# A change to a kernel

A Trainium2 kernel in Tile for eight cores. Each change is traced through the code before it is run; then its result is given, and at the end why.

## The inputs

From the reference program:

~~~python
kernel_name = 'mk_metaformer_d1_conv_nchw2048_r4_f9501d'
_drawn_inputs = setup_float32
def setup_float32(seed: int=0):
    np.random.seed(seed)
    _w = jnp.asarray
    def _rec_inputs():
        import jax
        import jax.numpy as jnp
        _gk = jax.random.key(0)
        x = -0.0003929 + 0.9999 * jax.random.normal(jax.random.fold_in(_gk, 1), (4, 512, 16, 32), jnp.float32)
        return x
    x = _rec_inputs()
    def _L0_conv_setup():
        import jax, jax.numpy as jnp
        import numpy as np
        B, L, H, D = (4, 512, 16, 32)
        KERNEL_SIZES = (3, 7, 15)
        C = H * D
        def _causal_dwconv(x_flat, w):
            k = w.shape[-1]
            return jax.lax.conv_general_dilated(x_flat, w, window_strides=(1,), padding=[(k - 1, 0)], dimension_numbers=('NCH', 'OIH', 'NCH'), feature_group_count=x_flat.shape[1])
        key = jax.random.key(0)
        k0, k1, k2, k3, k4 = jax.random.split(key, 5)
        x = jax.random.normal(k0, (B, L, H, D), dtype=jnp.float32)
        w3 = jax.random.normal(k1, (C, 1, 3), dtype=jnp.float32) * 0.02
        w7 = jax.random.normal(k2, (C, 1, 7), dtype=jnp.float32) * 0.02
        w15 = jax.random.normal(k3, (C, 1, 15), dtype=jnp.float32) * 0.02
        bound = 1.0 / np.sqrt(3 * D)
        w_mix = jax.random.uniform(k4, (D, 3 * D), dtype=jnp.float32, minval=-bound, maxval=bound)
        return {'x': x, 'w3': w3, 'w7': w7, 'w15': w15, 'w_mix': w_mix}
    _L0_conv_all = _L0_conv_setup()
    _L0_conv_in = {k: v for k, v in _L0_conv_all.items() if k in ('w3', 'w7', 'w15', 'w_mix')}
    del _L0_conv_all
    def _L0_ffn_setup():
        import jax, jax.numpy as jnp
        import numpy as np
        NUM_EXPERTS = 8
        TOP_K = 2
        FFN_DIM = 512
        HIDDEN_DIM = 1024
        key = jax.random.key(0)
        k0, k1, k2, k3, k4 = jax.random.split(key, 5)
        scale = 0.02
        return {'hidden_states': jax.random.normal(k0, (2, 256, FFN_DIM), dtype=jnp.float32), 'gate_w': jax.random.normal(k1, (NUM_EXPERTS, FFN_DIM), dtype=jnp.float32) * scale, 'w1': jax.random.normal(k2, (NUM_EXPERTS, FFN_DIM, HIDDEN_DIM), dtype=jnp.float32) * scale, 'w2': jax.random.normal(k3, (NUM_EXPERTS, HIDDEN_DIM, FFN_DIM), dtype=jnp.float32) * scale, 'w3': jax.random.normal(k4, (NUM_EXPERTS, FFN_DIM, HIDDEN_DIM), dtype=jnp.float32) * scale}
    _L0_ffn_all = _L0_ffn_setup()
    _L0_ffn_in = {k: v for k, v in _L0_ffn_all.items() if k in ('gate_w', 'w1', 'w2', 'w3')}
    del _L0_ffn_all
    return {'x': x, 'L0_conv_w3': _L0_conv_in['w3'], 'L0_conv_w7': _L0_conv_in['w7'], 'L0_conv_w15': _L0_conv_in['w15'], 'L0_conv_w_mix': _L0_conv_in['w_mix'], 'L0_ffn_gate_w': _L0_ffn_in['gate_w'], 'L0_ffn_w1': _L0_ffn_in['w1'], 'L0_ffn_w2': _L0_ffn_in['w2'], 'L0_ffn_w3': _L0_ffn_in['w3']}
def setup_float32(seed=0):
    import zlib
    import numpy as np
    out = dict(_drawn_inputs(seed))
    spreads = {}
    factors = {'L0_conv_w3': 4.47, 'L0_conv_w7': 3.127}
    for name, (base, spread) in spreads.items():
        noise = np.random.default_rng([zlib.crc32(name.encode()), seed]).standard_normal(out[name].shape)
        drawn = base * np.exp(spread * noise) if base else spread * noise
        out[name] = jnp.asarray(drawn.astype(out[name].dtype))
    for name, factor in factors.items():
        out[name] = (out[name] * factor).astype(out[name].dtype)
    return out
def setup_inputs():
    return {k: jnp.asarray(v).astype(jnp.bfloat16) for k, v in setup_float32(0).items()}
~~~

## The kernel

This version passes the check below.

~~~python
import concourse.bass as bass
from concourse import mybir
from concourse.libnrt import PhysicalAddress, get_dma_mask_from_physical
from concourse.replica_groups import logical_to_physical_core_id
F32 = mybir.dt.float32
BF = mybir.dt.bfloat16
I32 = mybir.dt.int32
ALU = mybir.AluOpType
ACT = mybir.ActivationFunctionType
ET = mybir.EngineType
C = 96
NCAP = 608
HALF = NCAP // 2
NB = NCAP + C
GROUPS = [list(range(8))]
SEGS = [
    [(slice(0, 160), slice(0, 160)), (slice(416, 512), slice(160, 256))],
    [(slice(160, 416), slice(0, 256))],
]
KS = [7] * 5 + [15] * 3
START0 = [(96 * i) % 512 for i in range(5)] + [(96 * h) % 512 for h in (13, 14, 15)]
START1 = [(96 * (i + 5)) % 512 for i in range(5)] + [(96 * h) % 512 for h in (10, 11, 12)]
def input_shard_spec():
    e8 = ("core_a", "core_b", "hbm")
    return {
        "x": (("core_a", "core_b"), None, None, None),
        "L0_ffn_w1": (e8, None, None),
        "L0_ffn_w2": (e8, None, None),
        "L0_ffn_w3": (e8, None, None),
    }
def kernel(tc, ins, outs):
    nc = tc.nc
    out = outs[0]
    x = ins["x"][0].rearrange("(u v) h d -> u v (h d)", v=4)
    wc3 = ins["L0_conv_w3"].rearrange("c o k -> c (o k)")
    wc7 = ins["L0_conv_w7"].rearrange("c o k -> c (o k)")
    wc15 = ins["L0_conv_w15"].rearrange("c o k -> c (o k)")
    w_mix = ins["L0_conv_w_mix"][:, :]
    gate_w = ins["L0_ffn_gate_w"][:, :]
    w1d = ins["L0_ffn_w1"][0].rearrange("(u v) h -> u v h", v=4)
    w3d = ins["L0_ffn_w3"][0].rearrange("(u v) h -> u v h", v=4)
    w2d = ins["L0_ffn_w2"][0].rearrange("(j k) f -> k j f", k=128)
    with (
        nc.allow_non_contiguous_dma("small layout loads"),
        nc.allow_low_precision("bf16 operands, fp32 accumulation"),
        tc.sbuf_pool(name="sb", bufs=1) as sb,
        tc.sbuf_pool(name="sgp", bufs=4) as sgp,
        tc.psum_pool(name="ps", bufs=8) as ps,
    ):
        def bank(name):
            return ps.tile([128, 512], F32, name=name, tag="bank")
        cnt_r = sb.tile([1, 8], F32, name="cnt_r")
        rx = [sb.tile([128, 8, C], BF, name=f"rx{k}") for k in range(4)]
        yr = [sb.tile([C, 8, 128], BF, name=f"yr{v}") for v in range(4)]
        gall = [sb.tile([128, 4, 512], BF, name=f"gall{v}") for v in range(4)]
        with tc.collective(
            replica_groups=GROUPS,
            shared_outs=[cnt_r[:]] + [t[:] for t in rx + yr + gall],
            sems=14,
        ) as cc, tc.manual_schedule(engines={ET.PE, ET.Activation, ET.DVE, ET.SP, ET.Pool}):
            s_cnt, s_x, s_y, s_g, s_l = cc.sems[0], cc.sems[1:5], cc.sems[5:9], cc.sems[9:13], cc.sems[13]
            V, S, G, T = nc.vector, nc.scalar, nc.gpsimd, nc.tensor
            pid = nc.partition_id()
            par = pid % 2
            def lin(a0, a1):
                return a0 + par * (a1 - a0) if a1 >= a0 else a0 - par * (a0 - a1)
            xt = sb.tile([128, 4, 576], BF, name="xt")
            xw = sb.tile([128, 8, 4, 96], BF, name="xw")
            xres = sb.tile([128, 4, 256], BF, name="xres")
            wtsA = sb.tile([96, 10, 7], BF, name="wtsA")
            wtsB = sb.tile([96, 6, 15], BF, name="wtsB")
            wmx = sb.tile([32, 96], BF, name="wmx")
            gws = sb.tile([8, 512], BF, name="gws")
            w1 = sb.tile([128, 4, 1024], BF, name="w1")
            w3 = sb.tile([128, 4, 1024], BF, name="w3")
            w2 = sb.tile([128, 8, 512], BF, name="w2")
            warm = sb.tile([128, 512], BF, name="warm")
            V.memset(wtsA[:], 0.0)
            V.memset(wtsB[:], 0.0)
            V.memset(warm[:], 0.0)
            nc.sync.dma_start(out=xt[:, :, 64:576], in_=x)
            S.dma_start(out=wtsA[:, 6:10, :], in_=wc7[64:448].rearrange("(h m) k -> m h k", m=96))
            nc.sync.dma_start(out=wmx[:], in_=w_mix)
            S.dma_start(out=wtsA[32:96, 5, :], in_=wc7[0:64])
            nc.sync.dma_start(out=wtsA[:, 0:5, 4:7], in_=wc3[0:480].rearrange("(h m) k -> m h k", m=96))
            nc.sync.dma_start(out=wtsA[0:32, 5, 4:7], in_=wc3[480:512])
            S.dma_start(out=wtsB[:, 1:6, :], in_=wc15[32:512].rearrange("(h m) k -> m h k", m=96))
            nc.sync.dma_start(out=wtsB[0:64, 0, 8:15], in_=wc7[448:512])
            nc.sync.dma_start(out=wtsB[64:96, 0, :], in_=wc15[0:32])
            nc.sync.dma_start(out=gws[:], in_=gate_w)
            for hh in range(2):
                nc.sync.dma_start(out=w1[:, :, hh * 512:(hh + 1) * 512], in_=w1d[:, :, hh * 512:(hh + 1) * 512])
                nc.sync.dma_start(out=w3[:, :, hh * 512:(hh + 1) * 512], in_=w3d[:, :, hh * 512:(hh + 1) * 512])
            nc.sync.dma_start(out=w2[:], in_=w2d)
            ident = sb.tile([128, 128], BF, name="ident")
            G.memset(ident[:], 0.0)
            G.affine_select(out=ident[:], in_=ident[:], compare_op=ALU.not_equal, fill=1.0,
                            base=0, pattern=[[-1, 128]], channel_multiplier=1)
            ones = sb.tile([128, 128], BF, name="ones")
            V.memset(ones[:], 1.0)
            eps6 = sb.tile([128, 1], F32, name="eps6")
            V.memset(eps6[:], 1e-6)
            mhalf = sb.tile([128, 1], F32, name="mhalf")
            V.memset(mhalf[:], -0.5)
            scr = sb.tile([128, 1], F32, name="scr")
            S.activation(out=scr[:], in_=eps6[:], func=ACT.Sqrt)
            wA = sb.tile([96, 5, 13, 32], BF, name="wA")
            wB = sb.tile([96, 3, 21, 32], BF, name="wB")
            for w, K in ((wA, 7), (wB, 15)):
                V.memset(w[:, :, 0:3, :], 0.0)
                V.memset(w[:, :, K + 3:K + 6, :], 0.0)
            xn = sb.tile([96, 8, 4, 132], BF, name="xn")
            V.memset(xn[:, :, :, 0:4], 0.0)
            one8 = sb.tile([1, 8], F32, name="one8")
            V.memset(one8[:], 1.0)
            tri = sb.tile([128, 128], BF, name="tri")
            io_i = sb.tile([128, C], I32, name="io_i")
            iota = sb.tile([128, C], BF, name="iota")
            G.iota(io_i[:], pattern=[[1, C]], base=1, channel_multiplier=0)
            def heat(n, cols=512):
                pwarm = bank("pwarm")
                for _ in range(n):
                    T.matmul(pwarm[:, 0:cols], lhsT=warm[:, 0:128], rhs=warm[:, 0:cols], start=True, stop=True)
            heat(8)
            def window(i, eng):
                base, step = (64 + 96 * i, 32) if i < 5 else (288 + 96 * (i - 5), 288)
                src = xt[:, :, bass.ds(base - par * step, 96)]
                (eng.copy if eng is S else eng.tensor_copy)(xw[:, i], src)
            wmT = sb.tile([96, 32], BF, name="wmT")
            def small_weights():
                pw = bank("pw")
                T.matmul(pw[0:96, 0:32], lhsT=wmx[:, :], rhs=ident[0:32, 0:32], start=True, stop=True)
                V.tensor_copy(wmT[:], pw[0:96, 0:32])
            def build_w(eng, i):
                if i < 5:
                    src, w, j, K = wtsA[:, bass.ds(lin(i, i + 5), 1), :], wA, i, 7
                else:
                    src, w, j, K = wtsB[:, bass.ds(lin(i - 2, i - 5), 1), :], wB, i - 5, 15
                eng.tensor_tensor(
                    out=w[:, j, 3:3 + K, :],
                    in0=src.rearrange("p o k -> p (o k)").unsqueeze(2).to_broadcast([96, K, 32]),
                    in1=wmT[:].unsqueeze(1).to_broadcast([96, K, 32]), op=ALU.mult)
            q = sb.tile([96, 8], F32, name="q")
            vr = sb.tile([96, 8], F32, name="vr")
            sd = sb.tile([96, 8], F32, name="sd")
            rs = sb.tile([96, 8], F32, name="rs")
            nm = sb.tile([96, 8], F32, name="nm")
            st = sb.tile([96, 8, 6], F32, name="st")
            mv = sb.tile([96, 8, 2], F32, name="mv")
            junk = sb.tile([128, 512], BF, name="junk")
            pts = {}
            grams = {}
            POS = {1: 0, 2: 1, 0: 2, 3: 3, 4: 4, 5: 5, 6: 6, 7: 7}
            SLOT = {p: i for i, p in POS.items()}
            def win(i, l_low):
                return xw[:, i, l_low, :]
            def gram(sl):
                pg = bank("pgram")
                for p in range(sl.start, sl.stop):
                    i, k = SLOT[p], p - sl.start
                    for vv in range(4):
                        T.matmul(pg[0:96, k * 96:(k + 1) * 96], lhsT=win(i, vv), rhs=win(i, vv),
                                 start=vv == 0, stop=vv == 3)
                    for vv in range(4):
                        T.matmul(pg[0:96, 400 + k:401 + k], lhsT=win(i, vv), rhs=ones[:, 0:1],
                                 start=vv == 0, stop=vv == 3)
                grams[sl.start] = pg
            def transp(i):
                pt = bank("pt")
                for vv in range(4):
                    T.matmul(pt[0:96, vv * 128:(vv + 1) * 128], lhsT=win(i, 3 - vv), rhs=ident[:],
                             start=True, stop=True)
                pts[i] = pt
            def bn(p):
                V.bn_stats(st[:, p, :], pts[SLOT[p]][0:96, :])
            def bn2(p):
                V.bn_aggr(mv[:, p, :], st[:, p, :])
                S.activation(out=sd[:, p:p + 1], in_=mv[:, p, 1:2], func=ACT.Sqrt, bias=eps6[0:96, :])
            def bn3(p):
                V.reciprocal(rs[:, p:p + 1], sd[:, p:p + 1])
                V.scalar_tensor_tensor(out=nm[:, p:p + 1], in0=mv[:, p, 0:1], scalar=-1.0, in1=rs[:, p:p + 1],
                                       op0=ALU.mult, op1=ALU.mult)
            def stats(sl):
                pg = grams[sl.start]
                n = sl.stop - sl.start
                ss = nm[:, sl]
                V.tensor_scalar(ss, pg[0:96, 400:400 + n], -1.0 / 512, None, op0=ALU.mult)
                for k in range(n):
                    V.scalar_tensor_tensor(out=junk[0:96, 0:96], in0=pg[0:96, k * 96:(k + 1) * 96], scalar=1.0,
                                           in1=ident[0:96, 0:96], op0=ALU.mult, op1=ALU.mult,
                                           accum_out=q[:, sl.start + k:sl.start + k + 1])
                    if k == 0:
                        V.scalar_tensor_tensor(out=vr[:, sl], in0=ss, scalar=-512.0, in1=ss,
                                               op0=ALU.mult, op1=ALU.mult)
                V.tensor_tensor(out=vr[:, sl], in0=vr[:, sl], in1=q[:, sl], op=ALU.add)
                V.tensor_scalar(vr[:, sl], vr[:, sl], 0.0, None, op0=ALU.max)
                S.activation(out=sd[:, sl], in_=vr[:, sl], func=ACT.Sqrt, bias=eps6[0:96, :], scale=1.0 / 512)
            def stats2(sl):
                V.reciprocal(rs[:, sl], sd[:, sl])
                V.tensor_tensor(out=nm[:, sl], in0=nm[:, sl], in1=rs[:, sl], op=ALU.mult)
            def evict(i, eng):
                src = pts[i][0:96, :].rearrange("p (v u) -> p v u", v=4)
                p = POS[i]
                if eng is S:
                    S.activation(out=xn[:, i, :, 4:132], in_=src, func=ACT.Identity,
                                 bias=nm[:, p:p + 1], scale=rs[:, p:p + 1])
                else:
                    V.tensor_scalar(xn[:, i, :, 4:132], src, rs[:, p:p + 1], nm[:, p:p + 1],
                                    op0=ALU.mult, op1=ALU.add)
            gA, gB = slice(2, 5), slice(5, 8)
            window(1, V)
            window(2, S)
            window(3, V)
            window(4, S)
            G.tensor_copy(xt[:, :, 0:64], xt[:, :, 512:576])
            window(0, G)
            window(5, G)
            small_weights()
            for i in (1, 2, 0, 3, 4):
                build_w(G, i)
            for i in range(5, 8):
                build_w(G, i)
            transp(1)
            transp(2)
            transp(3)
            transp(4)
            gram(gA)
            transp(0)
            bn(0)
            bn2(0)
            bn(1)
            bn3(0)
            bn2(1)
            evict(1, S)
            window(6, S)
            window(7, V)
            stats(gA)
            bn3(1)
            evict(2, S)
            stats2(gA)
            evict(0, V)
            evict(3, S)
            evict(4, S)
            x1 = sb.tile([128, 4, 256], BF, name="x1")
            cps = [None, None]
            def conv(i):
                b = i // 4
                if cps[b] is None:
                    cps[b] = bank("cp")
                cp = cps[b]
                K = KS[i]
                w = wA[:, i] if i < 5 else wB[:, i - 5]
                wf = w.rearrange("p k d -> p (k d)")
                offs = list(range(-(K - 1), 4))
                for o in offs:
                    ph, du = o % 4, o // 4
                    st0 = o + K - 1
                    T.matmul(cp[:, (i % 4) * 128:(i % 4 + 1) * 128],
                             lhsT=xn[:, i, 3 - ph, 4 + du:132 + du],
                             rhs=wf[:, st0 * 32:st0 * 32 + 128],
                             start=o == offs[0], stop=o == offs[-1])
            def resid(b, s0, s1):
                cpv = cps[b][:].rearrange("p (s v d) -> p v s d", s=4, v=4)
                c = slice(b * 128 + s0 * 32, b * 128 + s1 * 32)
                V.tensor_tensor(
                    out=x1[:, :, c].rearrange("p v (s d) -> p v s d", d=32),
                    in0=cpv[:, :, s0:s1, :],
                    in1=xres[:, ::-1, c].rearrange("p v (s d) -> p v s d", d=32),
                    op=ALU.add)
            G.tensor_copy(xres[:, :, 0:160], xt[:, :, bass.ds(64 + par * 160, 160)])
            G.tensor_copy(xres[:, :, 160:256], xt[:, :, bass.ds(480 - par * 96, 96)])
            conv(1)
            gram(gB)
            stats(gB)
            transp(5)
            stats2(gB)
            conv(2)
            transp(6)
            conv(0)
            transp(7)
            conv(3)
            evict(5, S)
            evict(6, V)
            evict(7, S)
            S.activation(out=scr[:], in_=eps6[:], func=ACT.Silu)
            resid(0, 0, 4)
            gwT = sb.tile([128, 4, 9], BF, name="gwT")
            ngs = sb.tile([128, 8], F32, name="ngs")
            V.memset(gwT[:, :, 8:9], 1.0)
            pg = bank("pg")
            g4 = gws[:].rearrange("e (u v) -> e v u", v=4)
            for vv in range(4):
                T.matmul(pg[:, vv * 8:(vv + 1) * 8], lhsT=g4[:, 3 - vv, :], rhs=ident[0:8, 0:8],
                         start=True, stop=True)
            V.tensor_copy(gwT[:, :, 0:8], pg[:, 0:32].rearrange("p (v e) -> p v e", v=4))
            conv(4)
            for vv in range(4):
                T.matmul(pg[:, 40:48], lhsT=ones[:], rhs=gwT[:, vv, 0:8], start=vv == 0, stop=vv == 3)
            V.tensor_scalar(ngs[:], pg[:, 40:48], -1.0 / 512, None, op0=ALU.mult)
            G.affine_select(out=tri[:], in_=ones[:], compare_op=ALU.is_gt, fill=0.0,
                            base=0, pattern=[[1, 128]], channel_multiplier=-1)
            V.tensor_copy(iota[:], io_i[:])
            xc = [sb.tile([128, NB], BF, name=f"xc{k}") for k in range(4)]
            for k in range(4):
                G.memset(xc[k][:], 0.0)
            y = sb.tile([128, 4, NB], BF, name="y")
            G.memset(y[:, :, NCAP:NB], 0.0)
            tn = sb.tile([128, 2, 512], BF, name="tn")
            z = sb.tile([128, 2, 8], F32, name="z")
            mx = sb.tile([128, 2, 8], F32, name="mx")
            mask = sb.tile([128, 2, 8], BF, name="mask")
            pm = sb.tile([128, 2, 8], F32, name="pm")
            sm = sb.tile([128, 2], F32, name="sm")
            ssq = sb.tile([128, 2], F32, name="ssq")
            v2 = sb.tile([128, 2], F32, name="v2")
            rs2 = sb.tile([128, 2], F32, name="rs2")
            nm2 = sb.tile([128, 2], F32, name="nm2")
            P = sb.tile([128, 2, 8, C], BF, name="P")
            pTs, pps = [None, None], [None, None]
            pl = bank("pl")
            def logits(t):
                tk = slice(t * 128, (t + 1) * 128)
                for vv in range(4):
                    T.matmul(pl[:, t * 16:t * 16 + 9], lhsT=x1[:, vv, tk], rhs=gwT[:, vv, :],
                             start=vv == 0, stop=vv == 3)
            pG = bank("pG")
            def tokT(t):
                tk = slice(t * 128, (t + 1) * 128)
                for vv in range(4):
                    T.matmul(pG[:, tk], lhsT=x1[:, vv, tk], rhs=x1[:, vv, tk], start=vv == 0, stop=vv == 3)
                pTs[t] = bank("pT")
                for vv in range(4):
                    T.matmul(pTs[t][:, vv * 128:(vv + 1) * 128], lhsT=x1[:, vv, tk], rhs=ident[:],
                             start=True, stop=True)
            def route(t):
                c = slice(t, t + 1)
                V.tensor_copy(sm[:, c], pl[:, t * 16 + 8:t * 16 + 9])
                V.scalar_tensor_tensor(out=z[:, t, :], in0=ngs[:], scalar=sm[:, c],
                                       in1=pl[:, t * 16:t * 16 + 8], op0=ALU.mult, op1=ALU.add)
                V.scalar_tensor_tensor(out=v2[:, c], in0=sm[:, c], scalar=-1.0 / 512 ** 2, in1=sm[:, c],
                                       op0=ALU.mult, op1=ALU.mult)
                V.max(out=mx[:, t, :], in_=z[:, t, :])
                V.tensor_scalar(nm2[:, c], sm[:, c], -1.0 / 512, None, op0=ALU.mult)
                V.tensor_scalar(mask[:, t, :], z[:, t, :], mx[:, t, 1:2], None, op0=ALU.is_ge)
            def lnstat(t):
                c = slice(t, t + 1)
                V.scalar_tensor_tensor(out=junk[:, 0:128], in0=pG[:, t * 128:(t + 1) * 128], scalar=1.0 / 512,
                                       in1=ident[:], op0=ALU.mult, op1=ALU.mult, accum_out=ssq[:, c])
                V.tensor_scalar(v2[:, c], v2[:, c], ssq[:, c], 0.0, op0=ALU.add, op1=ALU.max)
            def lnstat2(t):
                c = slice(t, t + 1)
                V.tensor_scalar(v2[:, c], v2[:, c], 1e-5, None, op0=ALU.add)
                G.tensor_tensor(out=rs2[:, c], in0=v2[:, c], in1=mhalf[:], op=ALU.pow)
                G.tensor_tensor(out=nm2[:, c], in0=nm2[:, c], in1=rs2[:, c], op=ALU.mult)
            def lnapply(t):
                c = slice(t, t + 1)
                S.activation(out=tn[:, t, 0:256], in_=pTs[t][:, 0:256],
                             func=ACT.Identity, bias=nm2[:, c], scale=rs2[:, c])
                V.tensor_scalar(tn[:, t, 256:512], pTs[t][:, 256:512], rs2[:, c], nm2[:, c],
                                op0=ALU.mult, op1=ALU.add)
            def place_mm(t):
                pps[t] = bank("pp")
                T.matmul(pps[t][:, 0:8], lhsT=tri[:], rhs=mask[:, t, :], start=True, stop=t == 0)
                if t == 1:
                    T.matmul(pps[t][:, 0:8], lhsT=ones[:], rhs=mask[:, 0, :], start=False, stop=True)
                    for tt in range(2):
                        T.matmul(pps[t][:, 8:16], lhsT=ones[:], rhs=mask[:, tt, :], start=tt == 0, stop=tt == 1)
            cnt = sb.tile([1, 8], F32, name="cnt")
            def place(t):
                V.scalar_tensor_tensor(out=pm[:, t, :], in0=pps[t][:, 0:8], scalar=1.0, in1=mask[:, t, :],
                                       op0=ALU.add, op1=ALU.mult)
            def place2(t):
                V.tensor_tensor(out=P[:, t], in0=iota[:].unsqueeze(1).to_broadcast([128, 8, C]),
                                in1=pm[:, t, :].unsqueeze(2).to_broadcast([128, 8, C]), op=ALU.is_equal)
            logits(0)
            tokT(0)
            conv(5)
            route(0)
            lnstat(0)
            place_mm(0)
            place(0)
            lnstat2(0)
            conv(6)
            place2(0)
            lnapply(0)
            resid(1, 0, 2)
            conv(7)
            resid(1, 2, 3)
            resid(1, 3, 4)
            heat(2)
            logits(1)
            tokT(1)
            route(1)
            heat(2)
            place_mm(1)
            lnstat(1)
            place(1)
            lnstat2(1)
            V.tensor_copy(cnt[:], pps[1][0:1, 8:16])
            place2(1)
            lnapply(1)
            inc = cc.remote_dma_broadcast_einops(cnt_r[:], cnt[:], remote_sem=s_cnt, rearrange="R p S -> S p R")
            cc.wait_inc(s_cnt, inc, acquire=[cnt_r[:]])
            xs = [sb.tile([128, 8, C], BF, name=f"xs{k}") for k in range(4)]
            pds = {}
            def disp_mm(vv, hh, t):
                if t == 0:
                    pds[vv, hh] = bank("pd")
                T.matmul(pds[vv, hh][:, 0:4 * C], lhsT=tn[:, t, vv * 128:(vv + 1) * 128],
                         rhs=P[:, t, 4 * hh:4 * hh + 4, :].rearrange("p e s -> p (e s)"),
                         start=t == 0, stop=t == 1)
            def disp_ev(vv):
                for hh in range(2):
                    o = xs[vv][:, 4 * hh:4 * hh + 4, :]
                    i_ = pds[vv, hh][:, 0:4 * C].rearrange("p (e s) -> p e s", e=4)
                    if hh == 0:
                        V.tensor_copy(o, i_)
                    else:
                        S.copy(o, i_)
                inc = cc.remote_dma_broadcast_einops(rx[vv][:], xs[vv][:], remote_sem=s_x[vv],
                                                     rearrange="R p S s -> S p R s")
                cc.wait_inc(s_x[vv], inc, acquire=[rx[vv][:]])
            for vv in range(2):
                for hh in range(2):
                    disp_mm(vv, hh, 0)
            heat(3)
            for vv in range(2):
                for hh in range(2):
                    disp_mm(vv, hh, 1)
                disp_ev(vv)
            for hh in range(2):
                disp_mm(2, hh, 0)
                disp_mm(2, hh, 1)
            disp_ev(2)
            csum = sb.tile([1, 8], F32, name="csum")
            V.tensor_tensor_scan(out=csum[:], data0=one8[:], data1=cnt_r[:], initial=0.0,
                                 op0=ALU.mult, op1=ALU.add)
            offi = sb.tile([1, 8], I32, name="offi")
            V.tensor_scalar(offi[:], csum[:], float(NCAP), None, op0=ALU.min)
            for hh in range(2):
                disp_mm(3, hh, 0)
                disp_mm(3, hh, 1)
            disp_ev(3)
            offs = [0]
            for c in (slice(0, 4), slice(4, 8)):
                offs += nc.values_load_multi_w_load_instructions(
                    offi[0:1, c], engines=(ET.DVE, ET.PE), min_val=0, max_val=NCAP,
                    skip_runtime_bounds_check_because="clamped to NCAP")[1]
            zs = sb.tile([128, 2], F32, name="zs")
            hrs = sb.tile([128, 2], F32, name="hrs")
            gm = sb.tile([128, 2, 8], F32, name="gm")
            G.tensor_tensor(out=zs[:], in0=mx[:, :, 0], in1=mx[:, :, 1], op=ALU.add)
            G.tensor_scalar(hrs[:], rs2[:], 0.5, None, op0=ALU.mult)
            G.tensor_scalar(gm[:], z[:], 2.0, None, op0=ALU.mult)
            G.tensor_tensor(out=gm[:], in0=gm[:], in1=zs[:].unsqueeze(2).to_broadcast([128, 2, 8]), op=ALU.subtract)
            for t in range(2):
                S.activation(out=gm[:, t, :], in_=gm[:, t, :], func=ACT.Tanh, scale=hrs[:, t:t + 1])
            G.tensor_scalar(gm[:], gm[:], 0.5, 0.5, op0=ALU.mult, op1=ALU.add)
            Pg = sb.tile([128, 2, 8, C], BF, name="Pg")
            for t in range(2):
                G.tensor_tensor(out=Pg[:, t], in0=P[:, t], in1=gm[:, t, :].unsqueeze(2).to_broadcast([128, 8, C]),
                                op=ALU.mult)
            for vv in range(4):
                for r in range(8):
                    V.tensor_copy(xc[vv][:, bass.ds(offs[r], C)], rx[vv][:, r])
            heat(8)
            PgT = sb.tile([C, 8, 256], BF, name="PgT")
            for e2 in range(4):
                pq = bank("pq")
                for k in range(4):
                    e, t = 2 * e2 + k // 2, k % 2
                    T.matmul(pq[0:C, k * 128:(k + 1) * 128], lhsT=Pg[:, t, e, :], rhs=ident[:],
                             start=True, stop=True)
                S.copy(PgT[:, 2 * e2:2 * e2 + 2, :].rearrange("p e t -> p (e t)"), pq[0:C, :])
            hT = sb.tile([128, 8, NCAP], BF, name="hT")
            ph = {}
            def ffn_in(j, hh, vs):
                cs = slice(hh * HALF, (hh + 1) * HALF)
                if vs[0] == 0:
                    ph[j, hh] = (bank("p1"), bank("p3"))
                for pt_, w in zip(ph[j, hh], (w1, w3)):
                    for vv in vs:
                        T.matmul(pt_[:, 0:HALF], lhsT=w[:, 3 - vv, j * 128:(j + 1) * 128],
                                 rhs=xc[vv][:, cs], start=vv == 0, stop=vv == 3)
                if vs[-1] == 3:
                    p1, p3 = ph[j, hh]
                    sg = sgp.tile([128, HALF], BF, name="sg", tag="sg")
                    S.activation(out=sg[:], in_=p1[:, 0:HALF], func=ACT.Silu)
                    V.tensor_tensor(out=hT[:, j, cs], in0=sg[:], in1=p3[:, 0:HALF], op=ALU.mult)
            for vv in range(4):
                for j in range(2):
                    for hh in range(2):
                        ffn_in(j, hh, (vv,))
            for j in range(2, 8):
                for hh in range(2):
                    ffn_in(j, hh, (0, 1, 2, 3))
            w2v = w2[:].rearrange("k j (u v) -> k j v u", v=4)
            def ffn_out(vv, hh):
                cs = slice(hh * HALF, (hh + 1) * HALF)
                py = bank("py")
                for j in range(8):
                    T.matmul(py[:, 0:HALF], lhsT=w2v[:, j, 3 - vv, :], rhs=hT[:, j, cs],
                             start=j == 0, stop=j == 7)
                if hh == 0:
                    V.tensor_copy(y[:, vv, cs], py[:, 0:HALF])
                else:
                    S.copy(y[:, vv, cs], py[:, 0:HALF])
            def send_back(vv):
                ys = sb.tile([C, 8, 128], BF, name=f"ys{vv}")
                for r4 in range(2):
                    pr = bank("pr")
                    for k in range(4):
                        r = 4 * r4 + k
                        T.matmul(pr[0:C, k * 128:(k + 1) * 128], lhsT=y[:, vv, bass.ds(offs[r], C)],
                                 rhs=ident[:], start=True, stop=True)
                    o = ys[:, 4 * r4:4 * r4 + 4, :].rearrange("p r u -> p (r u)")
                    if r4 == 0:
                        V.tensor_copy(o, pr[0:C, :])
                    else:
                        S.copy(o, pr[0:C, :])
                inc = cc.remote_dma_broadcast_einops(yr[vv][:], ys[:], remote_sem=s_y[vv],
                                                     rearrange="R p S u -> S p R u")
                cc.wait_inc(s_y[vv], inc, acquire=[yr[vv][:]])
            obs = {}
            def combine(vv):
                pc = bank("pc")
                for e in range(8):
                    T.matmul(pc[:, 0:256], lhsT=yr[vv][:, e, :], rhs=PgT[:, e, :], start=e == 0, stop=e == 7)
                ob = obs[vv] = sb.tile([128, 256], BF, name=f"ob{vv}")
                V.tensor_tensor(out=ob[:], in0=pc[:, 0:256], in1=x1[:, vv, :], op=ALU.add)
            def gather(vv, done):
                ob = obs[vv]
                ov = out.rearrange("b (u v) h d -> v u b (h d)", v=4)[3 - vv]
                for arm in tc.SwitchCoreId([ET.Pool, ET.SP]):
                    rank = arm.logical % 8
                    dst = logical_to_physical_core_id(arm.logical - rank, arm.node_id_4)
                    to = PhysicalAddress.from_phys(dst, node_id=arm.node_id_4)
                    mask_ = get_dma_mask_from_physical(arm.pa.phys, dst)
                    for c, o in SEGS[rank % 2]:
                        cc.remote_dma(gall[vv][:, rank // 2, c], ob[:, o], remote_sem=s_g[vv],
                                      local_sem=s_l, pid=to.pnc, routing_id=to.rid, dma_engine_mask=mask_)
                    if rank == 0:
                        inc = 0
                        for r in range(8):
                            src = logical_to_physical_core_id(arm.logical + r, arm.node_id_4)
                            inc += len(SEGS[r % 2]) * get_dma_mask_from_physical(src, dst).bit_count()
                        cc.wait_inc(s_g[vv], inc, acquire=[gall[vv][:]])
                        for b in (0, 2):
                            nc.sync.dma_start(out=ov[:, b:b + 2], in_=gall[vv][:, b:b + 2])
                    if done:
                        cc.wait_inc(s_l, 4 * len(SEGS[rank % 2]) * mask_.bit_count(),
                                    acquire_for_writing=[o[:] for o in obs.values()], block_collective=True)
            ffn_out(0, 0)
            ffn_out(0, 1)
            ffn_out(1, 0)
            send_back(0)
            ffn_out(1, 1)
            ffn_out(2, 0)
            send_back(1)
            ffn_out(2, 1)
            ffn_out(3, 0)
            send_back(2)
            combine(0)
            gather(0, False)
            ffn_out(3, 1)
            combine(1)
            send_back(3)
            gather(1, False)
            combine(2)
            gather(2, False)
            combine(3)
            gather(3, True)
~~~

## The check

Each version is built for the chip and then run in the instruction-level simulator with its race detector on. The run must end, and the outputs must be finite and agree with the reference within bounds. A version can fail by a data race, a semaphore race, a deadlock, NaN or inf, wrong values, a read of memory that it has not written, or a refusal by the build. The simulator fills memory that was never written with NaN and refuses most reads of bytes that still belong to an earlier tile. Tile gives a tile its slot at its first write; tiles of one tag take their slots in the order in which the code first writes them, while other ready work may be reordered; a deadlock over slots is found when the kernel is built.

## Change 1, to the kernel above

~~~diff
--- before.py
+++ after.py
@@ -56,14 +56,10 @@
         with tc.collective(
             replica_groups=GROUPS,
             shared_outs=[cnt_r[:]] + [t[:] for t in rx + yr + gall],
-            sems=14,
+            sems=15,
         ) as cc, tc.manual_schedule(engines={ET.PE, ET.Activation, ET.DVE, ET.SP, ET.Pool}):
-            s_cnt, s_x, s_y, s_g, s_l = cc.sems[0], cc.sems[1:5], cc.sems[5:9], cc.sems[9:13], cc.sems[13]
+            s_cnt, s_x, s_y, s_g, s_l, s_ly = cc.sems[0], cc.sems[1:5], cc.sems[5:9], cc.sems[9:13], cc.sems[13], cc.sems[14]
             V, S, G, T = nc.vector, nc.scalar, nc.gpsimd, nc.tensor
-            pid = nc.partition_id()
-            par = pid % 2
-            def lin(a0, a1):
-                return a0 + par * (a1 - a0) if a1 >= a0 else a0 - par * (a0 - a1)
             xt = sb.tile([128, 4, 576], BF, name="xt")
             xw = sb.tile([128, 8, 4, 96], BF, name="xw")
             xres = sb.tile([128, 4, 256], BF, name="xres")
@@ -75,9 +71,13 @@
             w3 = sb.tile([128, 4, 1024], BF, name="w3")
             w2 = sb.tile([128, 8, 512], BF, name="w2")
             warm = sb.tile([128, 512], BF, name="warm")
+            eps6 = sb.tile([128, 1], F32, name="eps6")
+            V.memset(eps6[:], 1e-6)
+            scr = sb.tile([128, 1], F32, name="scr")
+            S.activation(out=scr[:], in_=eps6[:], func=ACT.Sqrt)
             V.memset(wtsA[:], 0.0)
+            V.memset(warm[:], 0.0)
             V.memset(wtsB[:], 0.0)
-            V.memset(warm[:], 0.0)
             nc.sync.dma_start(out=xt[:, :, 64:576], in_=x)
             S.dma_start(out=wtsA[:, 6:10, :], in_=wc7[64:448].rearrange("(h m) k -> m h k", m=96))
             nc.sync.dma_start(out=wmx[:], in_=w_mix)
@@ -98,12 +98,8 @@
                             base=0, pattern=[[-1, 128]], channel_multiplier=1)
             ones = sb.tile([128, 128], BF, name="ones")
             V.memset(ones[:], 1.0)
-            eps6 = sb.tile([128, 1], F32, name="eps6")
-            V.memset(eps6[:], 1e-6)
             mhalf = sb.tile([128, 1], F32, name="mhalf")
             V.memset(mhalf[:], -0.5)
-            scr = sb.tile([128, 1], F32, name="scr")
-            S.activation(out=scr[:], in_=eps6[:], func=ACT.Sqrt)
             wA = sb.tile([96, 5, 13, 32], BF, name="wA")
             wB = sb.tile([96, 3, 21, 32], BF, name="wB")
             for w, K in ((wA, 7), (wB, 15)):
@@ -117,6 +113,7 @@
             io_i = sb.tile([128, C], I32, name="io_i")
             iota = sb.tile([128, C], BF, name="iota")
             G.iota(io_i[:], pattern=[[1, C]], base=1, channel_multiplier=0)
+            pars = {e: e.partition_id() % 2 for e in (V, S, G)}
             def heat(n, cols=512):
                 pwarm = bank("pwarm")
                 for _ in range(n):
@@ -124,7 +121,7 @@
             heat(8)
             def window(i, eng):
                 base, step = (64 + 96 * i, 32) if i < 5 else (288 + 96 * (i - 5), 288)
-                src = xt[:, :, bass.ds(base - par * step, 96)]
+                src = xt[:, :, bass.ds(base - pars[eng] * step, 96)]
                 (eng.copy if eng is S else eng.tensor_copy)(xw[:, i], src)
             wmT = sb.tile([96, 32], BF, name="wmT")
             def small_weights():
@@ -133,9 +130,9 @@
                 V.tensor_copy(wmT[:], pw[0:96, 0:32])
             def build_w(eng, i):
                 if i < 5:
-                    src, w, j, K = wtsA[:, bass.ds(lin(i, i + 5), 1), :], wA, i, 7
+                    src, w, j, K = wtsA[:, bass.ds(i + pars[eng] * 5, 1), :], wA, i, 7
                 else:
-                    src, w, j, K = wtsB[:, bass.ds(lin(i - 2, i - 5), 1), :], wB, i - 5, 15
+                    src, w, j, K = wtsB[:, bass.ds(i - 2 - pars[eng] * 3, 1), :], wB, i - 5, 15
                 eng.tensor_tensor(
                     out=w[:, j, 3:3 + K, :],
                     in0=src.rearrange("p o k -> p (o k)").unsqueeze(2).to_broadcast([96, K, 32]),
@@ -228,12 +225,12 @@
             transp(0)
             bn(0)
             bn2(0)
-            bn(1)
-            bn3(0)
-            bn2(1)
-            evict(1, S)
             window(6, S)
             window(7, V)
+            bn3(0)
+            evict(1, S)
+            bn(1)
+            bn2(1)
             stats(gA)
             bn3(1)
             evict(2, S)
@@ -242,12 +239,13 @@
             evict(3, S)
             evict(4, S)
             x1 = sb.tile([128, 4, 256], BF, name="x1")
-            cps = [None, None]
+            CB = [0, 0, 0, 0, 1, 1, 1, 2]
+            cps = {}
             def conv(i):
-                b = i // 4
-                if cps[b] is None:
+                b = CB[i]
+                if b not in cps:
                     cps[b] = bank("cp")
-                cp = cps[b]
+                k = i - CB.index(b)
                 K = KS[i]
                 w = wA[:, i] if i < 5 else wB[:, i - 5]
                 wf = w.rearrange("p k d -> p (k d)")
@@ -255,20 +253,21 @@
                 for o in offs:
                     ph, du = o % 4, o // 4
                     st0 = o + K - 1
-                    T.matmul(cp[:, (i % 4) * 128:(i % 4 + 1) * 128],
+                    T.matmul(cps[b][:, k * 128:(k + 1) * 128],
                              lhsT=xn[:, i, 3 - ph, 4 + du:132 + du],
                              rhs=wf[:, st0 * 32:st0 * 32 + 128],
                              start=o == offs[0], stop=o == offs[-1])
-            def resid(b, s0, s1):
-                cpv = cps[b][:].rearrange("p (s v d) -> p v s d", s=4, v=4)
-                c = slice(b * 128 + s0 * 32, b * 128 + s1 * 32)
+            def resid(b):
+                s0, n = CB.index(b), CB.count(b)
+                cpv = cps[b][:, 0:n * 128].rearrange("p (s v d) -> p v s d", s=n, v=4)
+                c = slice(s0 * 32, (s0 + n) * 32)
                 V.tensor_tensor(
                     out=x1[:, :, c].rearrange("p v (s d) -> p v s d", d=32),
-                    in0=cpv[:, :, s0:s1, :],
+                    in0=cpv,
                     in1=xres[:, ::-1, c].rearrange("p v (s d) -> p v s d", d=32),
                     op=ALU.add)
-            G.tensor_copy(xres[:, :, 0:160], xt[:, :, bass.ds(64 + par * 160, 160)])
-            G.tensor_copy(xres[:, :, 160:256], xt[:, :, bass.ds(480 - par * 96, 96)])
+            G.tensor_copy(xres[:, :, 0:160], xt[:, :, bass.ds(64 + pars[G] * 160, 160)])
+            G.tensor_copy(xres[:, :, 160:256], xt[:, :, bass.ds(480 - pars[G] * 96, 96)])
             conv(1)
             gram(gB)
             stats(gB)
@@ -283,7 +282,7 @@
             evict(6, V)
             evict(7, S)
             S.activation(out=scr[:], in_=eps6[:], func=ACT.Silu)
-            resid(0, 0, 4)
+            resid(0)
             gwT = sb.tile([128, 4, 9], BF, name="gwT")
             ngs = sb.tile([128, 8], F32, name="ngs")
             V.memset(gwT[:, :, 8:9], 1.0)
@@ -377,16 +376,15 @@
             conv(5)
             route(0)
             lnstat(0)
+            conv(6)
             place_mm(0)
             place(0)
             lnstat2(0)
-            conv(6)
             place2(0)
             lnapply(0)
-            resid(1, 0, 2)
             conv(7)
-            resid(1, 2, 3)
-            resid(1, 3, 4)
+            resid(1)
+            resid(2)
             heat(2)
             logits(1)
             tokT(1)
@@ -460,18 +458,14 @@
             for t in range(2):
                 G.tensor_tensor(out=Pg[:, t], in0=P[:, t], in1=gm[:, t, :].unsqueeze(2).to_broadcast([128, 8, C]),
                                 op=ALU.mult)
-            for vv in range(4):
-                for r in range(8):
-                    V.tensor_copy(xc[vv][:, bass.ds(offs[r], C)], rx[vv][:, r])
-            heat(8)
-            PgT = sb.tile([C, 8, 256], BF, name="PgT")
-            for e2 in range(4):
-                pq = bank("pq")
-                for k in range(4):
-                    e, t = 2 * e2 + k // 2, k % 2
-                    T.matmul(pq[0:C, k * 128:(k + 1) * 128], lhsT=Pg[:, t, e, :], rhs=ident[:],
-                             start=True, stop=True)
-                S.copy(PgT[:, 2 * e2:2 * e2 + 2, :].rearrange("p e t -> p (e t)"), pq[0:C, :])
+            left, ready, now = [0] * 4, [6 * v for v in range(4)], 0
+            while min(left) < 8:
+                vv = min((v for v in range(4) if left[v] < 8), key=lambda v: (max(ready[v], now), v))
+                now = max(ready[vv], now)
+                ready[vv], now = now + 2, now + 1
+                V.tensor_copy(xc[vv][:, bass.ds(offs[left[vv]], C)], rx[vv][:, left[vv]])
+                left[vv] += 1
+            heat(5)
             hT = sb.tile([128, 8, NCAP], BF, name="hT")
             ph = {}
             def ffn_in(j, hh, vs):
@@ -487,6 +481,15 @@
                     sg = sgp.tile([128, HALF], BF, name="sg", tag="sg")
                     S.activation(out=sg[:], in_=p1[:, 0:HALF], func=ACT.Silu)
                     V.tensor_tensor(out=hT[:, j, cs], in0=sg[:], in1=p3[:, 0:HALF], op=ALU.mult)
+            PgT = sb.tile([C, 8, 256], BF, name="PgT")
+            def gate_matrix():
+                for e2 in range(4):
+                    pq = bank("pq")
+                    for k in range(4):
+                        e, t = 2 * e2 + k // 2, k % 2
+                        T.matmul(pq[0:C, k * 128:(k + 1) * 128], lhsT=Pg[:, t, e, :], rhs=ident[:],
+                                 start=True, stop=True)
+                    S.copy(PgT[:, 2 * e2:2 * e2 + 2, :].rearrange("p e t -> p (e t)"), pq[0:C, :])
             for vv in range(4):
                 for j in range(2):
                     for hh in range(2):
@@ -494,6 +497,8 @@
             for j in range(2, 8):
                 for hh in range(2):
                     ffn_in(j, hh, (0, 1, 2, 3))
+                if j == 5:
+                    gate_matrix()
             w2v = w2[:].rearrange("k j (u v) -> k j v u", v=4)
             def ffn_out(vv, hh):
                 cs = slice(hh * HALF, (hh + 1) * HALF)
@@ -505,6 +510,7 @@
                     V.tensor_copy(y[:, vv, cs], py[:, 0:HALF])
                 else:
                     S.copy(y[:, vv, cs], py[:, 0:HALF])
+            yss = []
             def send_back(vv):
                 ys = sb.tile([C, 8, 128], BF, name=f"ys{vv}")
                 for r4 in range(2):
@@ -518,7 +524,8 @@
                         V.tensor_copy(o, pr[0:C, :])
                     else:
                         S.copy(o, pr[0:C, :])
-                inc = cc.remote_dma_broadcast_einops(yr[vv][:], ys[:], remote_sem=s_y[vv],
+                yss.append(ys)
+                inc = cc.remote_dma_broadcast_einops(yr[vv][:], ys[:], remote_sem=s_y[vv], local_sem=s_ly,
                                                      rearrange="R p S u -> S p R u")
                 cc.wait_inc(s_y[vv], inc, acquire=[yr[vv][:]])
             obs = {}
@@ -564,9 +571,11 @@
             gather(0, False)
             ffn_out(3, 1)
             combine(1)
+            gather(1, False)
             send_back(3)
-            gather(1, False)
             combine(2)
             gather(2, False)
             combine(3)
             gather(3, True)
+            cc.wait_inc(s_ly, 4 * nc.gpsimd.remote_dma_broadcast_local_sem_inc,
+                        acquire_for_writing=[t[:] for t in yss], block_collective=True)
~~~

### Trace

1. Hunks in order.
 - `sems=15` adds `s_ly = cc.sems[14]`. `pid`, `par` and `lin` are removed.
 - `eps6`, `scr` and the Sqrt move up; the memset of `warm` swaps with that of `wtsB`.
 - `pars` holds one parity per engine V, S, G; `window`, `build_w` and the `xres` copies use it.
 - `window(6, S)`, `window(7, V)` move ahead of `bn3(0)`; `bn(1)`, `bn2(1)` move after `evict(1, S)`.
 - Conv outputs go from two "cp" banks to three through `CB`; `resid(b)` handles a whole bank.
 - `place_mm(0)` moves after `conv(6)`; `resid(1)`, `resid(2)` replace three calls.
 - The `xc` copies are interleaved over `vv`; `heat(8)` becomes `heat(5)`; the `PgT` build becomes `gate_matrix()`, called after `j == 5`.
 - `send_back` gets `local_sem=s_ly`; `gather(1, False)` moves before `send_back(3)`; a final wait on `s_ly` is added.

2. Removed names. `par` was used in `window`, `build_w` (through `lin`) and the two `xres` copies; all four now use `pars`. `gather` uses `arm.logical`, not `pid`. No stale use remains in the printed lines.

3. Parity indices. `pars` has keys V, S, G. `window` is called with V for 1, 3, 7, with S for 2, 4, 6, with G for 0 and 5; `build_w` only with G. Each engine therefore uses its own value. Ranges: `window(0)` starts at 64 or 32; `window(4)` at 448 or 416; `window(5)` at 288 or 0; `window(7)` at 480 or 192, ending at 576 at most. `wtsA` row `i + 5` reaches 9 of 10. For `wtsB`, `i - 2 - 3` gives 0 to 2, and parity 0 gives 3 to 5 of 6, equal to the old `lin(i - 2, i - 5)`. Values and bounds are the same.

4. Startup moves. `eps6` is written by `V.memset(eps6[:], 1e-6)` before the Sqrt that reads it, and before `bn2` reads `eps6[0:96, :]`. The Activation queue waits on that one memset, then issues its weight loads, which wait on memsets in V that depend on nothing. `warm` is still written before `heat(8)`. No cycle is possible.

5. Statistics order. Could V and S wait on each other? S: window 2, window 4, sqrt(0), window 6, evict(1), sqrt(1), sqrt(gA), evict(2). V: window 1, window 3, `wmT`, bn(0), aggr(0), window 7, bn3(0), bn(1), aggr(1), stats(gA), bn3(1). bn3(0) needs sqrt(0), third on S, which needs aggr(0), earlier on V. evict(1) needs bn3(0) and `pts[1]`. sqrt(1), behind evict(1), needs aggr(1), which sits on V after bn3(0) but does not need sqrt(1). bn3(1) needs sqrt(1). Every edge points backward, so this drains. Window 6 reads columns 384..479 or 96..191 and window 7 480..575 or 192..287, all loaded by the `x` DMA.

6. Conv mapping. `CB = [0,0,0,0,1,1,1,2]`. i=0..3 gives bank 0, k=0..3; i=4,5,6 gives bank 1, k=0,1,2; i=7 gives bank 2, k=0. The first call is `conv(1)`, which creates `cps[0]`; `conv(4)` creates `cps[1]`; `conv(7)` creates `cps[2]`. `resid(1)`: s0=4, n=3, columns 0:384 as (s=3, v=4, d=32), c = 128:224. `resid(2)`: s0=7, n=1, columns 0:128, c = 224:256. With 0:128 from `resid(0)`, `x1` is covered exactly once, before `logits(1)` reads 128:256. Unwritten columns 384:512 of cp1 and 128:512 of cp2 are not read.

7. Accumulation in one bank. Each conv starts with `start=o == offs[0]` and finishes before the next group in its bank starts. The Trainium skill's PSUM page says the first-matmul flag clears written-bits over the whole bank but not data, so a finished slice keeps its values. Groups in a cp bank are not interleaved.

8. Bank collision. `resid(1)` reads cp1 while PE may run `conv(7)`, which now writes cp2, a different tile and bank. `resid(2)` needs `conv(7)` complete. `tokT` and `heat` use their own tiles.

9. Slots, strictest reading (tile n takes the slot of tile n−8). First writes: 1 pwarm, 2 pw, 3–6 pt1..pt4, 7 gramA, 8 pt0, 9 cp0, 10 gramB, 11–13 pt5..pt7, 14 pg, 15 cp1, 16 pl, 17 pG, 18 pT0, 19 pp0, 20 cp2, 21 pwarm, 22 pT1, 23 pwarm, 24 pp1.
 - 17 needs cp0 free: `resid(0)`, which needs conv 0..3, all earlier on PE.
 - 20 (new) needs pt6 free: `evict(6, V)`, long before.
 - 22 needs pg: the `ngs` read, before.
 - 23 needs cp1: `resid(1)`, needing conv 4..6, before; ahead of it on V are `place(0)` and `lnapply(0)`, whose matmuls are earlier too.
 - 24 needs pl: `route(1)`, which feeds its mask anyway.
 The pd tiles 25–28 need pG (`lnstat(1)`), pT0, pp0, cp2 (`resid(2)`): all earlier on V and S. No circular wait.

10. `place_mm(0)` after `conv(6)`: its mask comes from `route(0)` on V, which needs only `logits(0)`. `conv(6)` needs `evict(6, V)`, earlier still. Sound.

11. `xc` loop. ready = 0, 6, 12, 18. Trips: vv0 at times 0, 2, 4, then the tie at 6 goes to vv0 (r=3); at 7 vv1 r=0; at 8 vv0 r=4; in the middle vv2 joins once 12 is reached; the loop stops only when all four counts are 8, giving 32 copies. `left[vv]` rises by one, so per tile r runs 0..7 in order and the block for r+1 still overwrites the tail of r. Last start is at most 608, end 704 = NB. V may block on `rx[1]` before finishing `xc[0]`; does anything sending `rx[1]` wait on those copies? Every `disp_ev` stands before this loop, on all cores. Closed.

12. FFN banks and `gate_matrix`. `heat(5)` takes one bank; `ffn_in` at vv=0 opens eight (p1 and p3 for four pairs). The pd tiles are evacuated by `disp_ev(3)` before the `xc` copies, and pwarm is never read. At vv=3 each pair is read by Silu and the product, so j=2 reuses them. After j=5, four pq tiles follow; their frees are Silu and V products of earlier matmuls. `Pg` is built on Pool earlier, and `PgT` is complete in the code before `combine` reads it. S has `sg` of j=5 ahead of the pq copies, and `sgp` slots free through V, independent of `PgT`.

13. `gather(1)` before `send_back(3)`. On rank 0 a wait on `s_g[1]` may hold Pool or SP before `send_back(3)` is issued. It needs every core's `gather(1)`, thus `combine(1)`, thus `yr[1]`, from `send_back(1)` on all cores, issued before. No core's `gather(1)` needs `yr[3]`. PE order is unchanged. No cross-core cycle.

14. `s_ly`. Four broadcasts each add to the core's own `s_ly`; the single wait asks for `4 * nc.gpsimd.remote_dma_broadcast_local_sem_inc` after all four are issued. The DMA page warns that a partial count on a shared semaphore says nothing about one transfer, but the wait asks for the full total, so only all four meet it. `yss` holds four tiles. Whether each einops call adds exactly that constant is not printed; the Trainium skill does not say. `s_l` still totals four gathers.

15. Weighing. No step found a fault. The riskiest new access is the final `s_ly` wait, closed by its total over four `yss.append(ys)` broadcasts; next is the third cp bank, closed by `resid(2)` and `evict(6, V)` preceding reuse. The forecast is that the version passes, the remaining doubt being the library's increment constant.

Verdict before the run: it passes the check (chance of passing: 85 in 100).

### Result

The version passed the check.

## Why change 1 passed

A near version failed with a data race:

~~~text
concourse.bass_interp.WorkerRaceCondition: Worker process crashed during simulation: 2 (exit code 1), 3 (exit code 1), 6 (exit code 1), 7 (exit code 1)
Worker 2 raised bass_rust.RaceCondition: Single-core race (core 1)
WRITE(xc0_422) without proper synchronization with prior op WRITE(xc0_422) which is DVE instruction #83, but this WRITE is only synchronized with DVE instructions through #81.
Prior Instruction I-662 : DVE TensorCopy wait:S[DMAHOSTGEN2_88]>=16 out=[dt.bfloat16@xc0_422_set:[[704, 128], [1, 96]]] in=[dt.bfloat16@rx0_104_set:[[768, 128], [1, 96]]]  layer=timed_kernel
[cut]
~~~

From that version to this one:

~~~diff
--- before.py
+++ after.py
@@ -459,10 +459,11 @@
                 G.tensor_tensor(out=Pg[:, t], in0=P[:, t], in1=gm[:, t, :].unsqueeze(2).to_broadcast([128, 8, C]),
                                 op=ALU.mult)
-            for vv in range(4):
-                sem = tc.alloc_semaphore(f"compact{vv}")
-                with tc.tile_critical(done={(sem, 1): [xc[vv], rx[vv]]}):
-                    for r in range(8):
-                        cp = V.tensor_copy(xc[vv][:, bass.ds(offs[r], C)], rx[vv][:, r])
-                    cp.then_inc(sem, 1)
+            left, ready, now = [0] * 4, [6 * v for v in range(4)], 0
+            while min(left) < 8:
+                vv = min((v for v in range(4) if left[v] < 8), key=lambda v: (max(ready[v], now), v))
+                now = max(ready[vv], now)
+                ready[vv], now = now + 2, now + 1
+                V.tensor_copy(xc[vv][:, bass.ds(offs[left[vv]], C)], rx[vv][:, left[vv]])
+                left[vv] += 1
             heat(5)
             hT = sb.tile([128, 8, NCAP], BF, name="hT")
~~~

The weakest place is the compaction loop. Each `V.tensor_copy(xc[vv][:, bass.ds(offs[r], C)], rx[vv][:, r])` writes 96 columns from a runtime offset, so block r+1 can overwrite the tail of block r, and order decides the result. Tile tracks write-after-write on its tiles and generates the semaphores; the plain `V.tensor_copy` leaves the ordering to it. The earlier passing kernel had the same protection with its nested plain loops.

The near version put the eight copies in `with tc.tile_critical(...)`, which is for custom synchronization, and its only increment was `cp.then_inc(sem, 1)` on the last copy. Nothing there ordered one copy after another. The message fits: a write of `xc0_422` follows DVE instruction #83, `I-662`, while synchronized only through #81. `I-662` waits for `>=16` on a DMA semaphore, so it is likely the first block; the later write is cut off but is likely the next one.

The new interleaving is not the protection: the loop still issues r=0 to 3 of `xc[0]` back to back. The deciding rule, that successive Vector writes to possibly overlapping bytes need a synchronization, comes from the message. The Trainium skill's VectorE page supports it for read-after-write, saying the drain is no visibility fence; write-after-write on a chip is not run.

The trace in hindsight. The forecast was right. Step 11 came closest: it saw that "the block for r+1 still overwrites the tail of r", but closed only the order in the code and the cross-core wait, without naming Tile's generated waits as what orders the writes.

False steps: Step 11, "vv2 joins once 12 is reached": vv2 is first picked at time 16, after vv0 r=6, vv1 r=3, vv0 r=7 and vv1 r=4. Step 13, "may hold Pool or SP": a default `cc.wait_inc` holds no engine; only the later `nc.sync.dma_start` reading `gall` waits. Step 10, "which needs only `logits(0)`": `route(0)` also reads `ngs`, which the Vector engine writes earlier in its order, so the conclusion stands.

Step 14 left the increment constant of `s_ly` open, on lines not printed; the pass shows that the simulator met that wait and reported no race.

To carry over. When copies to runtime offsets of one tile may overlap, check that something orders each copy after the previous one: outside `tile_critical` Tile generates it, while inside it an increment on the last copy alone orders none of them.
